# A change to a kernel

A Trainium2 kernel in raw Bass. Each change is traced through the code before it is run; then its result is given, and at the end why.

## The inputs

From the reference program:

~~~python
kernel_name = 'mk_sandwich_d1_jaxref_r8_ff4c01'
_drawn_inputs = setup_inputs
def setup_inputs(seed: int=0):
    np.random.seed(seed)
    _w = jnp.asarray
    def _L0_attn_setup():
        import jax, jax.numpy as jnp
        import numpy as np
        B, S, EMB = (2, 256, 512)
        NHEADS, KVHEADS, HEAD_D = (32, 8, 128)
        SPLITS = (NHEADS * HEAD_D, KVHEADS * HEAD_D, KVHEADS * HEAD_D)
        key = jax.random.key(seed)
        k1, k2, k3 = jax.random.split(key, 3)
        q = jax.random.normal(k1, (B, S, EMB), dtype=jnp.float32)
        w_qkv = jax.random.normal(k2, (sum(SPLITS), EMB), dtype=jnp.float32) * 0.02
        w_dense = jax.random.normal(k3, (EMB, NHEADS * HEAD_D), dtype=jnp.float32) * 0.02
        return {'q': q, 'w_qkv': w_qkv, 'w_dense': w_dense}
    _L0_attn_in = _L0_attn_setup()
    def _L0_ffn_setup():
        import jax, jax.numpy as jnp
        import numpy as np
        BS = 128
        FP8_MAX = 448.0
        def act_quant(x):
            T, K = x.shape
            xb = x.reshape(T, K // BS, BS)
            amax = jnp.max(jnp.abs(xb), axis=-1)
            scale = amax / FP8_MAX + 1e-12
            xq = (xb / scale[:, :, None]).reshape(T, K)
            return (xq, scale)
        def linear_dsv3(x, wq, w_scale):
            T, K = x.shape
            N = wq.shape[0]
            xq, xs = act_quant(x)
            xdq = (xq.reshape(T, K // BS, BS) * xs[:, :, None]).reshape(T, K)
            wdq = (wq.reshape(N // BS, BS, K // BS, BS) * w_scale[:, None, :, None]).reshape(N, K)
            return xdq @ wdq.T
        key = jax.random.key(seed)
        ks = jax.random.split(key, 4)
        DIM, INTER = (512, 1792)
        def make_qweight(k, n, m):
            w = jax.random.normal(k, (n, m), dtype=jnp.float32) * 0.02
            wb = w.reshape(n // BS, BS, m // BS, BS)
            amax = jnp.max(jnp.abs(wb), axis=(1, 3))
            scale = amax / FP8_MAX + 1e-12
            wq = (wb / scale[:, None, :, None]).reshape(n, m)
            return (wq, scale)
        x = jax.random.normal(ks[0], (2, 128, DIM), dtype=jnp.float32)
        w1, w1_scale = make_qweight(ks[1], INTER, DIM)
        w3, w3_scale = make_qweight(ks[2], INTER, DIM)
        w2, w2_scale = make_qweight(ks[3], DIM, INTER)
        return {'x': x, 'w1': w1, 'w1_scale': w1_scale, 'w3': w3, 'w3_scale': w3_scale, 'w2': w2, 'w2_scale': w2_scale}
    _L0_ffn_in = _L0_ffn_setup()
    _d = {'L0_attn_q': _L0_attn_in['q'], 'L0_attn_w_qkv': _L0_attn_in['w_qkv'], 'L0_attn_w_dense': _L0_attn_in['w_dense'], 'L0_ffn_w1': _L0_ffn_in['w1'], 'L0_ffn_w1_scale': _L0_ffn_in['w1_scale'], 'L0_ffn_w3': _L0_ffn_in['w3'], 'L0_ffn_w3_scale': _L0_ffn_in['w3_scale'], 'L0_ffn_w2': _L0_ffn_in['w2'], 'L0_ffn_w2_scale': _L0_ffn_in['w2_scale']}
    _x0 = _d['L0_attn_q']
    _d['L0_attn_q'] = jax.random.normal(jax.random.fold_in(jax.random.key(seed), 1), (1, 1024, 512), dtype=_x0.dtype)
    del _x0
    return _d
def setup_inputs(seed=0):
    import zlib
    import numpy as np
    out = dict(_drawn_inputs(seed))
    spreads = {}
    factors = {}
    for name, (base, spread) in spreads.items():
        noise = np.random.default_rng([zlib.crc32(name.encode()), seed]).standard_normal(out[name].shape)
        drawn = base * np.exp(spread * noise) if base else spread * noise
        out[name] = jnp.asarray(drawn.astype(out[name].dtype))
    for name, factor in factors.items():
        out[name] = (out[name] * factor).astype(out[name].dtype)
    return out
~~~

## The kernel

This version passes the check below. Parts that the changes do not touch are left out, as marked.

~~~python
from contextlib import ExitStack
import concourse.bass as bass
from concourse import mybir
F32 = mybir.dt.float32
F32R = mybir.dt.float32r
ALU = mybir.AluOpType
ACT = mybir.ActivationFunctionType
AXX = mybir.AxisListType.X
P = 128
BANK = 512
KB = 1024
NEG = -1.0e38
EPS = 1e-5
FP8_MAX = 448.0
SCALE_FLOOR = 1e-12
def sandwich_kernel(nc, x, w_v, w_qk, w_dense, w_up, w_down, s_up, s_down, out):
    S, D = x.shape
    G, HG = w_dense.shape[0], w_dense.shape[2]
    KT = D // P
    NT = S // P
    C = w_up.shape[0]
    CW = w_up.shape[3] // 2
    CB = CW // P
    SCALE = float(P) ** -0.5
    TPB = BANK // P
    T = G * NT
# ... lines 27 to 30 left out
    ORDER = [t for a in range(NT // 2) for t in (NT // 2 - 1 - a, NT - 1 - a)]
# ... lines 32 to 35 left out
    def quad_heads(q):
        if q < G // 2:
            return ("k", q), ("k", G // 2 + q)
        r, head = (q - G // 2) // HG, (q - G // 2) % HG
        return ("q", 2 * r * HG + head), ("q", (2 * r + 1) * HG + head)
# ... lines 41 to 63 stand in the diff
            items += [("Y", t - 1, head) for head in shares[h]]
            if h == 2 and t + 2 < T:
# ... lines 66 to 97 stand in the diff
        return P if (i + 1) * P > BANK and (i + 1) * P % BANK == P else 0
    with ExitStack() as ctx:
        base = -(-nc.sbuf_base // 64) * 64
        def at(name, kb, shape, dt=F32):
            return nc.alloc_sbuf_tensor_at(name, shape, dt, offset=base + int(kb * KB))
        def sem(name):
            return ctx.enter_context(nc.semaphore(name))
        PARTS = ("hi", "lo")
# ... lines 106 to 113 left out
        raw = [at(f"raw{e}", 134 + 8 * e, [P, KT, BANK]) for e in range(2)]
        wv = [at(f"wv_{p}", 150 + 16 * n, [P, KT, 2 * BANK], F32R) for n, p in enumerate(PARTS)]
        xt = at("xt", 182, [P, NT, D])
# ... lines 117 to 122 left out
        kT = [[at(f"kT{e}_{p}", (198, 76)[e] + 4 * n, [P, S], F32R) for n, p in enumerate(PARTS)] for e in range(2)]
        y = at("y", 84, [P, NT, D])
# ... lines 125 to 134 stand in the diff
        spare = [214 * KB]
        def small(name, shape):
            count = 1
            for n in shape[1:]:
                count *= n
            here = spare[0]
            spare[0] += -(-count * 4 // 32) * 32
            assert base + spare[0] <= 224 * KB
            return nc.alloc_sbuf_tensor_at(name, shape, F32, offset=base + here)
# ... lines 144 to 146 left out
        s_down_b = small("s_down_b", [P, s_down.shape[1]])
        negmax, lsum, rsum = (small(n, [P, HG]) for n in ("negmax", "lsum", "rsum"))
# ... lines 149 to 155 stand in the diff
        h_sb = mask[:, 2 * CW:4 * CW].rearrange("p (s c) -> p s c", s=2)
        v_scr = nc.dram_tensor("v_scr", [G, P, NT, P], F32, kind="Internal").ap()
        k_scr = nc.dram_tensor("k_scr", [G, P, S], F32, kind="Internal").ap()
        q_scr = nc.dram_tensor("q_scr", [G * HG, P, S], F32, kind="Internal").ap()
        psS = ctx.enter_context(nc.psum_tensor("psS", [P, 2, S], F32))
        psT = ctx.enter_context(nc.psum_tensor("psT", [P, 2, BANK], F32))
# ... lines 162 to 166 left out
        wv0_in = [sem(f"wv0_in{k}") for k in range(KT)]
# ... lines 168 to 173 left out
        wd_in, ffn_in, out_done, ffn_free = sem("wd_in"), sem("ffn_in"), sem("out_done"), sem("ffn_free")
        const_ready = sem("const_ready")
# ... lines 176 to 178 left out
        stat_x, rstd_x, offset_x, xn_ready = (sem(n) for n in ("stat_x", "rstd_x", "offset_x", "xn_ready"))
        x_full, x_hi, x_lo, x32_ready = (sem(n) for n in ("x_full", "x_hi", "x_lo", "x32_ready"))
        vu_full, vu_done = sem("vu_full"), sem("vu_done")
        tsum_ready, tf_hi, tf_lo = sem("tsum_ready"), sem("tf_hi"), sem("tf_lo")
        ssum_ready, wa_hi, wa_lo, ws_hi, ws_lo = (sem(n) for n in ("ssum_ready", "wa_hi", "wa_lo", "ws_hi", "ws_lo"))
        p_full, w_done, a_done = sem("p_full"), sem("w_done"), sem("a_done")
        q_hi, q_lo, kv_hi, kv_lo = (sem(n) for n in ("q_hi", "q_lo", "kv_hi", "kv_lo"))
# ... lines 186 to 193 stand in the diff
        scaled, up_ready, down_ready = sem("scaled"), sem("up_ready"), sem("down_ready")
        gu_full, g_done, h_made, h_step, h_scaled, h_ready = (sem(n) for n in ("gu_full", "g_done", "h_made", "h_step",
                                                                              "h_scaled", "h_ready"))
        ht_full, ht_hi, ht_done, d_full, d_done = (sem(n) for n in ("ht_full", "ht_hi", "ht_done", "d_full", "d_done"))
        z_ready, fin_ready, last_ready = sem("z_ready"), sem("fin_ready"), sem("last_ready")
        block = ctx.enter_context(nc.Block())
        def tile_of(t, i):
            return t[:, :, i * P:(i + 1) * P]
# ... lines 202 to 204 left out
        def restored(e, piece):
            if piece < 2:
# ... lines 207 to 212 stand in the diff
            (a_hi, a_lo), (b_hi, b_lo) = a, b
            return [(a_hi, b_hi), (a_hi, b_lo), (a_lo, b_hi)]
# ... lines 215 to 217 left out
        def _(sp):
            def load_x(i):
                sp.dma_start(xt[:, i, :], x[i * P:(i + 1) * P, :]).then_inc(x_in[i], 16)
# ... lines 221 to 224 left out
            def load_q(t):
                g, i = t // NT, ORDER[t % NT]
                sp.dma_start(qT[t % 3][1][:].bitcast(F32),
                             q_scr[g * HG:(g + 1) * HG, :, i * P:(i + 1) * P].transpose([1, 0, 2])).then_inc(q_in[t % 3], 16)
            def load_dense(g):
                sp.dma_start(raw_wd[:], w_dense[g]).then_inc(wd_in, 16)
            def load_half(n):
# ... lines 232 to 238 stand in the diff
                load_x(i)
            for table, source in ((s_up_b, s_up), (s_down_b, s_down)):
                sp.dma_start(table[:], source.broadcast_to([P, source.shape[1]])).then_inc(scales_in, 16)
# ... lines 242 to 274 left out
            for t in range(3, T):
# ... lines 276 to 278 left out
                if n == 4 and g + 1 < G:
                    if g >= 1:
                        sp.wait_ge(o_full, g * NT)
# ... lines 282 to 295 stand in the diff
                sp.dma_start(raw_down[:], w_down[c]).then_inc(ffn_in, 16)
            for s, i in enumerate(ORDER):
# ... lines 298 to 303 left out
        @block.gpsimd
        def _(pool):
# ... lines 306 to 312 stand in the diff
                pool.wait_ge(wv_hi, f * KT + k + 1)
                cols = slice(f * BANK, (f + 1) * BANK)
                low(wv[1][:, k, cols], raw[f][:, k, :], wv[0][:, k, cols]).then_inc(wv_lo_pool, 1)
# ... lines 316 to 344 left out
            def split_dense(g, h):
# ... lines 346 to 349 left out
                hi, lo = (t[:, h, :] for t in wd[g % 2])
# ... lines 351 to 353 left out
            def norm_head(t, h):
                pool.wait_ge(r_done, softmax_count(t, h))
                cols = (ORDER[t % NT] + 1) * P
                nc.gpsimd.tensor_scalar(probs[:, h, 0:cols], probs[:, h, 0:cols], rsum[:, h:h + 1], 1.0,
# ... lines 358 to 366 stand in the diff
                    table, col, n, done = s_down_b, c * (CB * D // P) + (k - KT) * (D // P), D // P, down_ready
                blocks = source.rearrange("p (n c) -> p n c", c=P)
                scales = table[:, bass.ds(col, n)].unsqueeze(2).broadcast_to([P, n, P])
# ... lines 370 to 386 left out
            def quantise_hidden(n, slot):
                pool.wait_ge(h_scaled, n + 1)
                quantise(h_sb[:, slot, :], hs[:, slot, :], hr[:, slot, :], h_ready)
            def quantise_tile(s):
                pool.wait_ge(scaled, s + 1)
                quantise(y[:, ORDER[s], :], qs[:, s % 2, :], qr[:, s % 2, :], xn1_ready)
            def feed_forward_chunk(c, slot, following):
                for i in range(NT):
# ... lines 395 to 403 left out
                    elif i >= 2:
                        finish(i - 2)
            def finish(s):
                if s < NT:
                    inverse_root(rstd, mv, s, stat_fin, rstd_fin)
                if s >= 1:
                    i = ORDER[s - 1]
                    pool.wait_ge(z_ready, s)
                    nc.gpsimd.tensor_tensor(x1[:, i, :], x1[:, i, :], y[:, i, :], ALU.add).then_inc(fin_ready, 1)
            nc.gpsimd.memset(half[:], -0.5).then_inc(const_ready, 1)
            nc.gpsimd.memset(ident[:], 0.0).then_inc(const_ready, 1)
            pool.wait_ge(const_ready, 2)
            nc.gpsimd.affine_select(out=ident[:], in_=ident[:], compare_op=ALU.not_equal, fill=1.0, base=0,
                                    pattern=[[-1, P]], channel_multiplier=1).then_inc(const_ready, 1)
# ... lines 418 to 451 left out
            for kind, *args in ATTENTION:
# ... lines 453 to 461 left out
                elif kind == "W":
                    if args == [0]:
                        pool.wait_ge(scales_in, 32)
# ... lines 465 to 491 stand in the diff
            feed_forward_chunk(C - 2, 1, True)
            feed_forward_chunk(C - 1, 0, False)
            for s in (NT - 2, NT - 1):
                finish(s)
        @block.scalar
        def _(act):
            def normalise_x(i):
                act.wait_ge(offset_x, i + 1)
                nc.scalar.activation(xt[:, i, :], xt[:, i, :], ACT.Identity, bias=nmean[:, i:i + 1],
                                     scale=rstd[:, i:i + 1]).then_inc(xn_ready, 1)
# ... lines 502 to 507 left out
            def hi_of_x(i):
                act.wait_ge(x_full, i + 1)
                bank = psS[:, i % 4 // 2, i % 2 * BANK:(i % 2 + 1) * BANK]
                nc.scalar.copy(x_rows(xf[0], i), bank.rearrange("p (k c) -> p k c", c=P)).then_inc(x_hi, 1)
# ... lines 512 to 535 left out
            def restore_q(t):
                act.wait_ge(q_in[t % 3], 16 * (t // 3 + 1))
                hi, lo = (u[:] for u in qT[t % 3])
                nc.scalar.copy(hi, lo.bitcast(F32)).then_inc(q_hi, 1)
            def hi_of_turn(item):
                dst = turned(item)[0]
                act.wait_ge(t_full, TURN[item] + 1)
                src = psT[:, TURN[item] % 2, 0:dst.shape[1] * P].rearrange("p (a b) -> p a b", b=P)
                nc.scalar.copy(dst, src).then_inc(t_hi, 1)
            def exponentials(t, h):
                act.wait_ge(s_done, softmax_count(t, h))
# ... lines 547 to 586 stand in the diff
            for u in range(UNITS):
                if u + 2 < NT:
# ... lines 589 to 627 left out
                    restore_q(FIRST_Q[q])
            exponentials(0, 2)
# ... lines 630 to 636 stand in the diff
                elif kind == "RKV":
                    restore_kv(*args)
                elif kind == "RQ":
                    restore_q(*args)
# ... lines 641 to 668 stand in the diff
            def link(instruction):
                own[0] += 1
                instruction.then_inc(own_step, 1)
# ... lines 672 to 694 stand in the diff
                lo_part(x_rows(xf[1], i), bank.rearrange("p (k c) -> p k c", c=P), x_rows(xf[0], i)).then_inc(x_lo, 1)
            def values_weight(k):
# ... lines 697 to 725 left out
            def lo_of_turn(item):
                hi, lo = turned(item)
                dve.wait_ge(t_hi, TURN[item] + 1)
                src = psT[:, TURN[item] % 2, 0:lo.shape[1] * P].rearrange("p (a b) -> p a b", b=P)
                lo_part(lo, src, hi).then_inc(t_done, 1)
            def add_projection(t):
                dve.wait_ge(y_full, t + 1)
                tile = y[:, ORDER[t % NT], :]
                if t < NT:
                    nc.vector.tensor_copy(tile, psY).then_inc(y_done, 1)
                else:
# ... lines 737 to 751 stand in the diff
            def block_scale(scale, mx):
                return nc.vector.tensor_scalar(scale, mx, 1.0 / FP8_MAX, SCALE_FLOOR, ALU.mult, ALU.add)
            def tile_scales(s):
                slot = s % 2
                dve.wait_ge(x1n_ready, s + 1)
                if s >= 2:
                    dve.wait_ge(xn1_ready, s - 1)
# ... lines 759 to 768 stand in the diff
                                        ALU.mult).then_inc(h_made, 1)
                dve.wait_ge(h_made, n + 1)
                block_max(h_sb[:, slot, :], hmax[:, slot, :]).then_inc(h_step, 1)
                dve.wait_ge(h_step, 2 * n + 1)
                block_scale(hs[:, slot, :], hmax[:, slot, :]).then_inc(h_step, 1)
                dve.wait_ge(h_step, 2 * n + 2)
                nc.vector.reciprocal(hr[:, slot, :], hs[:, slot, :]).then_inc(h_scaled, 1)
            def lo_of_hidden(n, slot):
                dve.wait_ge(ht_hi, n + 1)
                lo_part(hT[1][:, slot, :], psS[:, slot, BANK:BANK + CW], hT[0][:, slot, :]).then_inc(ht_done, 1)
            def add_down(n, s, first):
                dve.wait_ge(d_full, n + 1)
                tile, bank = y[:, ORDER[s], :], psOY[:, s % 2, :]
                if first:
                    nc.vector.tensor_copy(tile, bank).then_inc(d_done, 1)
                else:
                    nc.vector.tensor_tensor(tile, bank, tile, ALU.add).then_inc(d_done, 1)
# ... lines 786 to 803 left out
            for q in range(QUADS):
# ... lines 805 to 841 left out
                nc.vector.tensor_tensor(cA[:, BANK:S], quad_bank[3], u2[:], ALU.add).then_inc(w_done, 1)
            inverse_sum(0, 2)
# ... lines 844 to 851 stand in the diff
                    inverse_sum(*args)
                elif kind == "A":
                    add_projection(*args)
# ... lines 855 to 904 stand in the diff
            for m in range(2 * NT):
                feed_forward_step((C - 2) * NT + m, m)
# ... lines 907 to 917 stand in the diff
                terms = [t for lhs, rhs in pieces for t in split_passes(lhs, rhs)]
                for k, (a, b) in enumerate(terms):
                    last = nc.tensor.matmul(dst, a, b, start=(start and k == 0), stop=(stop and k == len(terms) - 1),
                                            skip_group_check=resumed)
                return last
            def turn_tile(bank, src):
                for m in range(KT):
                    last = nc.tensor.transpose(bank[:, m * P:(m + 1) * P], src[:, m * P:(m + 1) * P], ident[:])
                return last
            def warm(count):
                for _ in range(count):
                    nc.tensor.transpose(psS[:, 1, BANK:BANK + P], ident[:], ident[:])
# ... lines 930 to 1025 left out
            def output_share(t, h):
                if h == 0:
                    pe.wait_ge(o_done, t + 1)
                    if t == 0:
                        pe.wait_ge(w_done, 5 * QUADS)
                    else:
                        pe.wait_ge(y_done, t)
                    if t % NT == 0:
                        pe.wait_ge(wd_ready, (t // NT + 1) * HG)
                terms = split_passes([u[:, h * P:(h + 1) * P] for u in oT], [u[:, h, :] for u in wd[t // NT % 2]])
                for k, (a, b) in enumerate(terms):
# ... lines 1037 to 1047 stand in the diff
                product(psS[:, slot, 0:BANK], [([t[:, m, i * P:(i + 1) * P] for t in xn1T], [t[:, m, :] for t in up])
                                               for m in range(KT)]).then_inc(gu_full, 1)
            def turn_hidden(n, slot):
                pe.wait_ge(h_ready, n + 1)
                if not isinstance(n, int) or n >= 2:
                    pe.wait_ge(ht_done, n - 1)
                for m in range(CB):
                    last = nc.tensor.transpose(psS[:, slot, BANK + m * P:BANK + (m + 1) * P],
                                               h_sb[:, slot, m * P:(m + 1) * P], ident[:])
                last.then_inc(ht_full, 1)
            def down(n, slot, weights):
                pe.wait_ge(ht_done, n + 1)
                if not isinstance(n, int) or n >= 2:
                    pe.wait_ge(d_done, n - 1)
                product(psOY[:, slot, :], [([t[:, slot, m * P:(m + 1) * P] for t in hT],
# ... lines 1063 to 1071 stand in the diff
                    turn_x(u + 2)
            for q in range(QUADS):
# ... lines 1074 to 1077 left out
            for item in ATTENTION:
# ... lines 1079 to 1081 left out
                elif kind == "P":
                    turn_probs(item)
                elif kind == "PV":
# ... lines 1085 to 1110 stand in the diff
                    parity = (m // NT + 1) % 2
                    if m % NT == 0:
                        pe.wait_ge(up_ready, (2 * KT) * r + (2 + m // NT) * KT)
# ... lines 1114 to 1121 left out
def kernel(L0_attn_q, L0_attn_w_qkv, L0_attn_w_dense, L0_ffn_w1, L0_ffn_w1_scale, L0_ffn_w3, L0_ffn_w3_scale,
# ... lines 1123 to 1127 left out
    S, D = x.shape
    KT, G, HG, C = D // P, 8, 4, 7
# ... lines 1130 to 1134 left out
    w_v = columns(qkv[nq + nkv:]).reshape(P, KT, 2, G * P // 2).transpose(2, 0, 1, 3)
# ... lines 1136 to 1143 left out
    F = w1.shape[0]
    CW = F // C
    CB = CW // P
    w_up = np.concatenate([a.reshape(C, CW, KT, P).transpose(0, 3, 2, 1) for a in (w1, w3)], axis=3)
# ... lines 1148 to 1152 left out
    arrays, args = {}, []
# ... lines 1154 to 1161 left out
~~~

## The check

Each version is built for the chip and then run in the instruction-level simulator with its race detector on. The run must end, and the outputs must be finite and agree with the reference within bounds. A version can fail by a data race, a semaphore race, a deadlock, NaN or inf, wrong values, a read of memory that it has not written, or a refusal by the build. The simulator fills memory that was never written with NaN and refuses most reads of bytes that still belong to an earlier tile.

## Change 1, to the kernel above

~~~diff
--- before.py
+++ after.py
@@ -41,23 +41,17 @@
     VALUES = ([(i, 0) for i in range(NT)] + [(i, 1) for i in range(NT // 2, NT)] + [(i, 1) for i in range(NT // 2)])
     def p_banks(t):
         return (ORDER[t % NT] + TPB) // TPB
-    NORMS = [[("center_y", 2), ("scales", 4)], [("norm_y", 2)], [("center_x1", 3), ("residual", 2)],
-             [("norm_x1", 3), ("stat_x1", 2)]]
     PIECES_KV = 4
     def step_items(t):
-        s, g, items, following, two = t % NT, t // NT, [], t < T - 1, p_banks(t) == 2
+        s, g, items, two = t % NT, t // NT, [], p_banks(t) == 2
         last = g == G - 1
         if t == 0:
             shares = [[], [], [], []]
-        elif not two:
-            shares = [[], [0], [1], [2, 3]]
         else:
-            shares = [[], [0], [1], []] if following else [[], [0, 1], [], [2]]
-        exps = [("E", t + 1, h) for h in range(HG) if following]
+            shares = [[], [0], [1], []] if two else [[], [0], [1], [2, 3]]
+        exps = [("E", t + 1, h) for h in range(HG)]
         for h in range(HG):
-            items.append(("P", t, 0, h))
-            if following:
-                items.append(("S", t + 1, h))
+            items += [("P", t, 0, h), ("S", t + 1, h)]
             if h >= 1:
                 items += exps[:1]
                 del exps[:1]
@@ -66,32 +60,47 @@
                 items.append(("RQ", t + 2))
             if not last and s in (4, 5) and h % 2:
                 items.append(("RKV", g + 1, (s - 4) * 2 + h // 2))
-            if last:
-                items += [(kind, s - lag) for kind, lag in NORMS[h] if s >= lag]
+            if last and s >= 2:
+                items += [[("NY", s - 2)], [("RX", s - 2)], [], [("OX", s - 2)]][h]
+            if last and s >= 3 and h == 1:
+                items.append(("X1", s - 3))
         if two:
-            if following:
-                items += [("P", t, 1, 0), *exps, ("Y", t - 1, 2), ("P", t, 1, 1), ("Y", t - 1, 3),
-                          ("P", t, 1, 2), ("PV", t, 0), ("P", t, 1, 3), ("PV", t, 1)]
-            else:
-                items += [("P", t, 1, 0), ("Y", t - 1, 3), ("P", t, 1, 1), ("P", t, 1, 2), ("PV", t, 0), ("PV", t, 1),
-                          ("P", t, 1, 3)]
-        items += exps if not two else []
+            items += [("P", t, 1, 0), *exps, ("Y", t - 1, 2), ("P", t, 1, 1), ("Y", t - 1, 3),
+                      ("P", t, 1, 2), ("PV", t, 0), ("P", t, 1, 3), ("PV", t, 1)]
+        else:
+            items += exps
         if t >= 1:
             items.append(("A", t - 1))
-        if last:
-            if 1 <= s <= KT or s >= NT - CB:
-                items.append(("W", s - 1 if s <= KT else KT + s - (NT - CB)))
-            items += [(kind, s - lag) for kind, lag in (("stat_y", 1), ("root_y", 1), ("root_x1", 2), ("quantise", 4))
-                      if s >= lag]
-        elif s in (4, 6):
+        if last and s >= 1:
+            items.append(("SY", s - 1))
+        if last and s >= 2:
+            items += [("NX", s - 2), ("QX", s - 2)]
+        if g == G - 2 and s < KT:
+            items.append(("W", s))
+        if last and 2 <= s < 2 + CB:
+            items.append(("W", KT + s - 2))
+        if not last and s in (4, 6):
             items.append(("D", g + 1, (s - 4) // 2))
         items += [("PV", t, j) for j in range(2 if two else 0, ORDER[s] + 1)]
         items.append(("O", t))
+        if last and s >= 1:
+            items.append(("OY", s - 1))
         return items
-    ATTENTION = [item for t in range(T) for item in step_items(t)]
-    TURN = {item: k for k, item in enumerate(item for item in ATTENTION if item[0] == "P")}
-    T_ATT = len(TURN)
-    assert T_ATT % 2 == 0
+    def end_items():
+        t = T - 1
+        assert ORDER[NT - 1] == TPB and C >= 2
+        return [("P", t, 0, 0), ("NY", 5), ("GU", 0), ("Y", t - 1, 0), ("P", t, 0, 1), ("RX", 5), ("Y", t - 1, 1),
+                ("P", t, 0, 2), ("H", 0), ("Y", t - 1, 2), ("P", t, 0, 3), ("OX", 5), ("Y", t - 1, 3), ("A", t - 1),
+                ("X1", 4), ("NX", 5), ("P", t, 1, 0), ("SY", 6), ("P", t, 1, 1), ("QX", 5), ("PV", t, 0),
+                ("P", t, 1, 2), ("PV", t, 1), ("P", t, 1, 3), ("OY", 6), ("GU", 1), ("PV", t, 2), ("NY", 6),
+                ("PV", t, 3), ("PV", t, 4), ("O", t), ("RX", 6), ("TH", 0), ("GU", 2), ("H", 1),
+                *(("Y", t, h) for h in range(HG)), ("A", t), ("SY", 7), ("OX", 6), ("NX", 6), ("TH", 1), ("X1", 5),
+                ("GU", 3), ("QX", 6), ("H", 2), ("OY", 7), ("NY", 7), ("DN", 0), ("TH", 2), ("W1", 0), ("GU", 4),
+                ("RX", 7), ("H", 3), ("DN", 1), ("TH", 3), ("X1", 6), ("W1", 1), ("GU", 5), ("OX", 7), ("NX", 7),
+                ("H", 4), ("DN", 2), ("QX", 7), ("TH", 4), ("W1", 2), ("GU", 6), ("H", 5), ("DN", 3), ("TH", 5),
+                ("W1", 3), ("X1", 7), ("DN", 4), ("GU", 7), ("H", 6), ("DN", 5), ("TH", 6), ("W1", 4), ("H", 7), ("W1", 5)]
+    ATTENTION = [item for t in range(T - 1) for item in step_items(t)] + end_items()
+    TURN = {item: k for k, item in enumerate(item for item in ATTENTION if item[0] in ("P", "X1"))}
     def softmax_count(t, h):
         return t * HG + h + 1
     def score_offset(i):
@@ -125,10 +134,11 @@
         qT = [[at(f"qT{e}_{p}", 150 + 4 * e + 2 * n, [P, HG, P], F32R) for n, p in enumerate(PARTS)] for e in range(3)]
         raw_wd = at("raw_wd", 134, [P, HG, D])
         xn1T = [at(f"xn1T_{p}", 100 + 16 * n, [P, KT, S], F32R) for n, p in enumerate(PARTS)]
+        raw_up0 = at("raw_up0", 100, [P, KT, 2 * CW])
         raw_up = at("raw_up", 134, [P, KT, 2 * CW])
         raw_down = at("raw_down", 142, [P, CB, D])
         hT = [at(f"hT_{p}", 146 + 2 * n, [P, 2, CW], F32R) for n, p in enumerate(PARTS)]
-        up_w = [[at(f"up{e}_{p}", (162, 0)[e] + 8 * n, [P, KT, 2 * CW], F32R) for n, p in enumerate(PARTS)]
+        up_w = [[at(f"up{e}_{p}", (162, 56)[e] + 8 * n, [P, KT, 2 * CW], F32R) for n, p in enumerate(PARTS)]
                 for e in range(2)]
         down_w = [at(f"down_{p}", 182 + 8 * n, [P, 2 * CB, D], F32R) for n, p in enumerate(PARTS)]
         x1 = at("x1", 198, [P, NT, D])
@@ -149,7 +159,7 @@
         st = small("st", [P, 2, 6])
         mv, mv1 = small("mv", [P, NT, 2]), small("mv1", [P, NT, 2])
         rstd, rstd1, nmean, nmean1 = (small(n, [P, NT]) for n in ("rstd", "rstd1", "nmean", "nmean1"))
-        half = small("half", [P, 1])
+        half = small("half", [P, 2])
         amax, qs, qr = (small(n, [P, 2, KT]) for n in ("amax", "qs", "qr"))
         hmax, hs, hr = (small(n, [P, 2, CB]) for n in ("hmax", "hs", "hr"))
         g_sb = mask[:, 0:2 * CW].rearrange("p (s c) -> p s c", s=2)
@@ -186,8 +196,8 @@
         wd_ready = sem("wd_ready")
         stat_y, stat_x1, stat_fin = (sem(f"stat_{n}") for n in ("y", "x1", "fin"))
         rstd_fin, rstd_y, rstd_x1 = sem("rstd_fin"), sem("rstd_y"), sem("rstd_x1")
-        centered, yn_ready, x1n_ready, own_step, xn1_ready = (sem(n) for n in ("centered", "yn_ready", "x1n_ready",
-                                                                              "own_step", "xn1_ready"))
+        offset_y, offset_x1, offset_fin = (sem(f"offset_{n}") for n in ("y", "x1", "fin"))
+        yn_ready, x1n_ready, own_step, xn1_ready = (sem(n) for n in ("yn_ready", "x1n_ready", "own_step", "xn1_ready"))
         t_full, t_hi, t_done = sem("t_full"), sem("t_hi"), sem("t_done")
         s_full, s_done, e_done, r_done, p_ready = (sem(n) for n in ("s_full", "s_done", "e_done", "r_done", "p_ready"))
         o_full, o_hi, o_done, y_full, y_done = (sem(n) for n in ("o_full", "o_hi", "o_done", "y_full", "y_done"))
@@ -207,6 +217,8 @@
                 return [t[:, piece * BANK:(piece + 1) * BANK] for t in kT[e]]
             return [t[:, (piece - 2) * TPB:(piece - 1) * TPB, :] for t in v[e]]
         def turned(item):
+            if item[0] == "X1":
+                return [tile_of(u, ORDER[item[1]]) for u in xn1T]
             _, t, b, h = item
             return [u[:, b * TPB:min((b + 1) * TPB, ORDER[t % NT] + 1), h * P:(h + 1) * P] for u in pT]
         def split_passes(a, b):
@@ -232,7 +244,15 @@
                 if n >= 2:
                     sp.wait_ge(wa_lo, 3 * (n - 1))
                 sp.dma_start(raw[n % 2][:], w_qk[n]).then_inc(raw_in[n % 2], 16)
-            for i in range(5):
+            def load_values_weight(k):
+                sp.dma_start(raw[0][:, k, :], w_v[0, :, k, :]).then_inc(wv0_in[k], 16)
+            load_x(0)
+            load_values_weight(0)
+            load_values_weight(1)
+            load_x(1)
+            load_values_weight(2)
+            load_values_weight(3)
+            for i in range(2, 5):
                 load_x(i)
             sp.dma_start(raw[1][:], w_v[1]).then_inc(wv1_in, 16)
             for i in range(5, NT):
@@ -282,14 +302,14 @@
                     load_kv(g + 1)
                     sp.wait_ge(wd_ready, (g + 1) * HG)
                     load_dense(g + 1)
-                if t == T - NT + 2:
-                    sp.wait_ge(wd_ready, G * HG)
-                    sp.dma_start(raw_up[:], w_up[0]).then_inc(ffn_in, 16)
+                if t == T - 2 * NT:
+                    sp.dma_start(raw_up0[:], w_up[0]).then_inc(ffn_in, 16)
                     sp.dma_start(raw_down[:], w_down[0]).then_inc(ffn_in, 16)
                 if t == T - NT + 3:
                     sp.wait_ge(o_full, (G - 1) * NT)
                     for i in ORDER:
                         sp.dma_start(x1[:, i, :], x[i * P:(i + 1) * P, :]).then_inc(x_in[i], 16)
+            sp.wait_ge(wd_ready, G * HG)
             with sp.Fori(1, C) as c:
                 sp.wait_ge(ffn_free, c)
                 sp.dma_start(raw_up[:], w_up[c]).then_inc(ffn_in, 16)
@@ -306,7 +326,7 @@
             PIECES = KT + CB
             def inverse_root(rs, means, i, stat, done):
                 pool.wait_ge(stat, i + 1)
-                nc.gpsimd.tensor_tensor(rs[:, i:i + 1], means[:, i, 1:2], half[:], ALU.pow).then_inc(done, 1)
+                nc.gpsimd.tensor_tensor(rs[:, i:i + 1], means[:, i, 1:2], half[:, 0:1], ALU.pow).then_inc(done, 1)
             def low(dst, source, hi):
                 return nc.gpsimd.tensor_tensor(dst, source, hi.bitcast(F32), ALU.subtract)
             def values_weight(f, k):
@@ -358,9 +378,9 @@
                                         ALU.mult, ALU.mult).then_inc(p_ready, 1)
             def wait_apart():
                 pool.sem_inc(pool_passed, 1)
-            def prepare(c, slot, k):
+            def prepare(c, slot, k, up=raw_up):
                 if k < KT:
-                    source, (hi, lo) = raw_up[:, k, :], [t[:, k, :] for t in up_w[slot]]
+                    source, (hi, lo) = up[:, k, :], [t[:, k, :] for t in up_w[slot]]
                     table, col, n, done = s_up_b, c * (KT * 2 * CB) + k * 2 * CB, 2 * CB, up_ready
                 else:
                     source, (hi, lo) = raw_down[:, k - KT, :], [t[:, slot * CB + k - KT, :] for t in down_w]
@@ -465,27 +485,20 @@
                         pool.wait_ge(ffn_in, 32)
                     if args == [KT]:
                         pool.wait_ge(y_full, (G - 1) * NT)
-                    prepare(0, 0, *args)
-                elif kind == "root_y":
+                    prepare(0, 0, *args, raw_up0)
+                elif kind == "SY":
                     inverse_root(rstd, mv, *args, stat_y, rstd_y)
-                elif kind == "root_x1":
+                elif kind == "RX":
                     inverse_root(rstd1, mv1, *args, stat_x1, rstd_x1)
-                elif kind == "quantise":
+                elif kind == "QX":
                     quantise_tile(*args)
-            inverse_root(rstd, mv, NT - 1, stat_y, rstd_y)
-            quantise_tile(NT - 4)
-            inverse_root(rstd1, mv1, NT - 2, stat_x1, rstd_x1)
-            for n in range(NT):
-                quantise_hidden(n, n % 2)
-                if n < 3:
-                    quantise_tile(NT - 3 + n)
-                if n == 0:
-                    inverse_root(rstd1, mv1, NT - 1, stat_x1, rstd_x1)
-                if n == 1:
-                    pool.wait_ge(ffn_in, 64)
-                    pool.wait_ge(o_full, T)
-                if 1 <= n <= PIECES:
-                    prepare(1, 1, n - 1)
+                elif kind == "H":
+                    quantise_hidden(args[0], args[0] % 2)
+                elif kind == "W1":
+                    if args == [0]:
+                        pool.wait_ge(ffn_in, 64)
+                        pool.wait_ge(t_full, TURN["P", T - 1, 1, HG - 1] + 1)
+                    prepare(1, 1, *args)
             with pool.Fori(0, (C - 3) // 2) as r:
                 for e in range(2):
                     feed_forward_chunk(2 * r + 1 + e, (1 + e) % 2, True)
@@ -547,40 +560,33 @@
                 row = probs[:, h, 0:(ORDER[t % NT] + 1) * P]
                 nc.scalar.activation(row, row, ACT.Exp, bias=negmax[:, h:h + 1], scale=-1.0,
                                      accum_out=lsum[:, h:h + 1]).then_inc(e_done, 1)
-            def center(dst, src, negmean, s, stat):
-                act.wait_ge(stat, s + 1)
-                nc.scalar.activation(dst, src, ACT.Identity, bias=negmean[:, s:s + 1]).then_inc(centered, 1)
-            def norm(dst, rs, s, root, uses, done):
-                act.wait_ge(centered, uses)
-                act.wait_ge(root, s + 1)
-                nc.scalar.activation(dst, dst, ACT.Copy, scale=rs[:, s:s + 1]).then_inc(done, 1)
-            def norms(kind, s):
+            def norm_y(s):
                 tile = y[:, ORDER[s], :]
-                if kind == "center_y":
-                    center(tile, tile, nmean, s, stat_y)
-                elif kind == "norm_y":
-                    norm(tile, rstd, s, rstd_y, max(2 * s, 1), yn_ready)
-                elif kind == "center_x1":
-                    center(tile, x1[:, ORDER[s], :], nmean1, s, stat_x1)
-                elif kind == "norm_x1":
-                    norm(tile, rstd1, s, rstd_x1, min(2 * s + 3, 2 * NT), x1n_ready)
-            def hi_of_xn1(i):
-                act.wait_ge(t_full, T_ATT + i + 1)
-                nc.scalar.copy(tile_of(xn1T[0], ORDER[i]),
-                               psT[:, i % 2, :].rearrange("p (a b) -> p a b", b=P)).then_inc(t_hi, 1)
+                act.wait_ge(offset_y, s + 1)
+                nc.scalar.activation(tile, tile, ACT.Identity, bias=nmean[:, s:s + 1],
+                                     scale=rstd[:, s:s + 1]).then_inc(yn_ready, 1)
+            def norm_x1(s):
+                act.wait_ge(offset_x1, s + 1)
+                nc.scalar.activation(y[:, ORDER[s], :], x1[:, ORDER[s], :], ACT.Identity, bias=nmean1[:, s:s + 1],
+                                     scale=rstd1[:, s:s + 1]).then_inc(x1n_ready, 1)
+            def norm_fin(s):
+                tile = y[:, ORDER[s], :]
+                act.wait_ge(offset_fin, s + 1)
+                nc.scalar.activation(tile, tile, ACT.Identity, bias=nmean[:, s:s + 1],
+                                     scale=rstd[:, s:s + 1]).then_inc(z_ready, 1)
             def silu_gate(n, slot):
                 act.wait_ge(gu_full, n + 1)
                 nc.scalar.activation(g_sb[:, slot, :], psS[:, slot, 0:CW], ACT.Silu).then_inc(g_done, 1)
             def hi_of_hidden(n, slot):
                 act.wait_ge(ht_full, n + 1)
                 nc.scalar.copy(hT[0][:, slot, :], psS[:, slot, BANK:BANK + CW]).then_inc(ht_hi, 1)
-            for k in range(KT):
-                act.dma_start(raw[0][:, k, :], w_v[0, :, k, :]).then_inc(wv0_in[k], 16)
+            act.wait_ge(const_ready, 1)
+            nc.scalar.copy(half[:, 1:2], half[:, 0:1])
             values_weight(0, 0)
+            normalise_x(0)
             values_weight(0, 1)
-            normalise_x(0)
+            hi_of_x(0)
             values_weight(0, 2)
-            hi_of_x(0)
             values_weight(0, 3)
             normalise_x(1)
             hi_of_x(1)
@@ -630,7 +636,7 @@
             exponentials(0, 3)
             for item in ATTENTION:
                 kind, *args = item
-                if kind == "P":
+                if kind in ("P", "X1"):
                     hi_of_turn(item)
                 elif kind == "E":
                     exponentials(*args)
@@ -641,28 +647,28 @@
                 elif kind == "O":
                     act.wait_ge(o_full, args[0] + 1)
                     nc.scalar.copy(oT[0][:], psO).then_inc(o_hi, 1)
-                elif kind in ("center_y", "norm_y", "center_x1", "norm_x1"):
-                    norms(kind, *args)
-            for n in range(NT + 1):
-                if n >= 1:
-                    silu_gate(n - 1, (n - 1) % 2)
-                for i in ((0, 1) if n == 0 else (n + 1,)):
-                    if i < NT:
-                        hi_of_xn1(i)
-                if n < 2:
-                    norms("center_y", NT - 2 + n)
-                    norms("norm_y", NT - 2 + n)
-                if n < 3:
-                    norms("center_x1", NT - 3 + n)
-                    norms("norm_x1", NT - 3 + n)
-                if n >= 2:
-                    hi_of_hidden(n - 2, n % 2)
-            with act.Fori(0, (C - 1) // 2) as r:
+                elif kind == "NY":
+                    norm_y(*args)
+                elif kind == "NX":
+                    norm_x1(*args)
+                elif kind == "GU":
+                    silu_gate(args[0], args[0] % 2)
+                elif kind == "TH":
+                    hi_of_hidden(args[0], args[0] % 2)
+            with act.Fori(0, (C - 3) // 2) as r:
                 for m in range(2 * NT):
                     n = (2 * NT) * r + NT + m
                     silu_gate(n, m % 2)
                     hi_of_hidden(n - 1, (m - 1) % 2)
+            for m in range(2 * NT):
+                n = (C - 2) * NT + m
+                silu_gate(n, m % 2)
+                hi_of_hidden(n - 1, (m - 1) % 2)
+                if m - 3 >= NT:
+                    norm_fin(m - 3 - NT)
             hi_of_hidden(C * NT - 1, (C * NT - 1) % 2)
+            for s in range(NT - 3, NT):
+                norm_fin(s)
         @block.vector
         def _(dve):
             own = [0]
@@ -672,23 +678,19 @@
                 dve.wait_ge(own_step, own[0])
             def lo_part(dst, source, hi):
                 return nc.vector.tensor_tensor(dst, source, hi.bitcast(F32), ALU.subtract)
-            def statistics(src, s, means, done, negmean=None):
+            def statistics(src, s, means, done):
                 link(nc.vector.bn_stats(st[:, s % 2, :], src))
                 link(nc.vector.bn_aggr(means[:, s, :], st[:, s % 2, :]))
-                if negmean is not None:
-                    nc.vector.tensor_scalar(negmean[:, s:s + 1], means[:, s, 0:1], -1.0, None, ALU.mult)
                 nc.vector.tensor_scalar(means[:, s, 1:2], means[:, s, 1:2], EPS, None, ALU.add).then_inc(done, 1)
-            def normalise(dst, src, means, rs, s):
-                return nc.vector.tensor_scalar(dst, src, means[:, s, 0:1], rs[:, s:s + 1], ALU.subtract, ALU.mult)
+            def offset(negmean, means, rs, s, root, done):
+                dve.wait_ge(root, s + 1)
+                nc.vector.tensor_scalar(negmean[:, s:s + 1], means[:, s, 0:1], rs[:, s:s + 1], -1.0, ALU.mult,
+                                        ALU.mult).then_inc(done, 1)
             def x_statistics(i):
                 dve.wait_ge(x_in[i], 16)
-                link(nc.vector.bn_stats(st[:, i % 2, :], xt[:, i, :]))
-                link(nc.vector.bn_aggr(mv[:, i, :], st[:, i % 2, :]))
-                nc.vector.tensor_scalar(mv[:, i, 1:2], mv[:, i, 1:2], EPS, None, ALU.add).then_inc(stat_x, 1)
+                statistics(xt[:, i, :], i, mv, stat_x)
             def x_offset(i):
-                dve.wait_ge(rstd_x, i + 1)
-                nc.vector.tensor_scalar(nmean[:, i:i + 1], mv[:, i, 0:1], rstd[:, i:i + 1], -1.0, ALU.mult,
-                                        ALU.mult).then_inc(offset_x, 1)
+                offset(nmean, mv, rstd, i, rstd_x, offset_x)
             def lo_of_x(i):
                 dve.wait_ge(x_hi, i + 1)
                 bank = psS[:, i % 4 // 2, i % 2 * BANK:(i % 2 + 1) * BANK]
@@ -737,15 +739,13 @@
                     nc.vector.tensor_tensor(tile, psY, tile, ALU.add).then_inc(y_done, 1)
             def output_statistics(s):
                 dve.wait_ge(y_done, (G - 1) * NT + s + 1)
-                statistics(y[:, ORDER[s], :], s, mv, stat_y, nmean)
+                statistics(y[:, ORDER[s], :], s, mv, stat_y)
             def residual(s):
                 i = ORDER[s]
                 dve.wait_ge(x_in[i], 32)
                 dve.wait_ge(yn_ready, s + 1)
                 link(nc.vector.tensor_tensor(x1[:, i, :], x1[:, i, :], y[:, i, :], ALU.add))
-            def residual_statistics(s):
-                i = ORDER[s]
-                statistics(x1[:, i, :], s, mv1, stat_x1, nmean1)
+                statistics(x1[:, i, :], s, mv1, stat_x1)
             def block_max(src, mx):
                 return nc.vector.tensor_reduce(mx, src.rearrange("p (n c) -> p n c", c=P), AXX, ALU.max,
                                                apply_absolute_value=True)
@@ -759,10 +759,6 @@
                 link(block_max(y[:, ORDER[s], :], amax[:, slot, :]))
                 link(block_scale(qs[:, slot, :], amax[:, slot, :]))
                 nc.vector.reciprocal(qr[:, slot, :], qs[:, slot, :]).then_inc(scaled, 1)
-            def lo_of_xn1(i):
-                hi, lo = (tile_of(t, ORDER[i]) for t in xn1T)
-                dve.wait_ge(t_hi, T_ATT + i + 1)
-                lo_part(lo, psT[:, i % 2, :].rearrange("p (a b) -> p a b", b=P), hi).then_inc(t_done, 1)
             def make_hidden(n, slot):
                 dve.wait_ge(g_done, n + 1)
                 nc.vector.tensor_tensor(h_sb[:, slot, :], psS[:, slot, CW:2 * CW], g_sb[:, slot, :],
@@ -844,8 +840,10 @@
             inverse_sum(0, 3)
             for item in ATTENTION:
                 kind, *args = item
-                if kind == "P":
+                if kind in ("P", "X1"):
                     lo_of_turn(item)
+                    if kind == "X1" and args[0] >= NT - 2:
+                        link(nc.vector.memset(y[:, ORDER[args[0]], :], 0.0))
                 elif kind == "S":
                     masked_max(*args)
                 elif kind == "E":
@@ -855,50 +853,31 @@
                 elif kind == "O":
                     dve.wait_ge(o_hi, args[0] + 1)
                     lo_part(oT[1][:], psO, oT[0][:]).then_inc(o_done, 1)
-                elif kind == "stat_y":
+                elif kind == "SY":
                     output_statistics(*args)
-                elif kind == "residual":
+                elif kind == "OY":
+                    offset(nmean, mv, rstd, *args, rstd_y, offset_y)
+                elif kind == "RX":
                     residual(*args)
-                elif kind == "stat_x1":
-                    residual_statistics(*args)
-                elif kind == "scales":
+                elif kind == "OX":
+                    offset(nmean1, mv1, rstd1, *args, rstd_x1, offset_x1)
+                elif kind == "QX":
                     tile_scales(*args)
-            for n in range(NT + 1):
-                if n >= 1:
-                    make_hidden(n - 1, (n - 1) % 2)
-                for i in ((0, 1) if n == 0 else (n + 1,)):
-                    if i < NT:
-                        lo_of_xn1(i)
-                    if NT - 2 <= i < NT:
-                        link(nc.vector.memset(y[:, ORDER[i], :], 0.0))
-                if n == 0:
-                    add_projection(T - 1)
-                    output_statistics(NT - 1)
-                if n >= 2:
-                    lo_of_hidden(n - 2, n % 2)
-                if n < 4:
-                    tile_scales(NT - 4 + n)
-                if n < 2:
-                    residual(NT - 2 + n)
-                    residual_statistics(NT - 2 + n)
-                if n >= 3:
-                    add_down(n - 3, n - 3, True)
+                elif kind == "H":
+                    make_hidden(args[0], args[0] % 2)
+                elif kind == "TH":
+                    lo_of_hidden(args[0], args[0] % 2)
+                elif kind == "DN":
+                    add_down(args[0], args[0], True)
             def feed_forward_step(n, m):
                 make_hidden(n, m % 2)
                 lo_of_hidden(n - 1, (m - 1) % 2)
                 add_down(n - 2, (m - 2) % NT, False)
-            def finish(s):
-                if s < NT:
-                    dve.wait_ge(d_done, (C - 1) * NT + s + 1)
-                    statistics(y[:, ORDER[s], :], s, mv, stat_fin)
-                if s >= 1:
-                    tile = y[:, ORDER[s - 1], :]
-                    dve.wait_ge(rstd_fin, s)
-                    normalise(tile, tile, mv, rstd, s - 1).then_inc(z_ready, 1)
-                if s == NT:
-                    dve.wait_ge(z_ready, NT)
-                    nc.vector.tensor_tensor(x1[:, ORDER[s - 1], :], x1[:, ORDER[s - 1], :], tile,
-                                            ALU.add).then_inc(last_ready, 1)
+            def finish_statistics(s):
+                dve.wait_ge(d_done, (C - 1) * NT + s + 1)
+                statistics(y[:, ORDER[s], :], s, mv, stat_fin)
+            def finish_offset(s):
+                offset(nmean, mv, rstd, s, rstd_fin, offset_fin)
             with dve.Fori(0, (C - 3) // 2) as r:
                 for m in range(2 * NT):
                     feed_forward_step((2 * NT) * r + NT + m, m)
@@ -907,11 +886,19 @@
                 if m == 2 * NT - 1:
                     lo_of_hidden(C * NT - 1, 1)
                 if m - 2 >= NT:
-                    finish(m - 2 - NT)
-            for s in (NT - 2, NT - 1):
-                add_down((C - 1) * NT + s, s, False)
-                finish(s)
-            finish(NT)
+                    finish_statistics(m - 2 - NT)
+                if m - 3 >= NT:
+                    finish_offset(m - 3 - NT)
+            add_down((C - 1) * NT + NT - 2, NT - 2, False)
+            finish_statistics(NT - 2)
+            finish_offset(NT - 3)
+            add_down((C - 1) * NT + NT - 1, NT - 1, False)
+            finish_statistics(NT - 1)
+            finish_offset(NT - 2)
+            finish_offset(NT - 1)
+            i = ORDER[NT - 1]
+            dve.wait_ge(z_ready, NT)
+            nc.vector.tensor_tensor(x1[:, i, :], x1[:, i, :], y[:, i, :], ALU.add).then_inc(last_ready, 1)
         @block.tensor
         def _(pe):
             def product(dst, pieces, start=True, stop=True, resumed=False):
@@ -1037,11 +1024,11 @@
                     last = nc.tensor.matmul(psY, a, b, start=(h == 0 and k == 0), stop=(h == HG - 1 and k == 2))
                 if h == HG - 1:
                     last.then_inc(y_full, 1)
-            def turn_xn1(i):
-                if i >= 0:
-                    pe.wait_ge(t_done, T_ATT + i - 1)
-                pe.wait_ge(xn1_ready, i + 1)
-                turn_tile(psT[:, i % 2, :], y[:, ORDER[i], :]).then_inc(t_full, 1)
+            def turn_xn1(item):
+                s, turn = item[1], TURN[item]
+                pe.wait_ge(t_done, turn - 1)
+                pe.wait_ge(xn1_ready, s + 1)
+                turn_tile(psT[:, turn % 2, :], y[:, ORDER[s], :]).then_inc(t_full, 1)
             def gate_up(n, slot, i, up):
                 if not isinstance(n, int) or n >= 2:
                     pe.wait_ge(h_made, n - 1)
@@ -1063,9 +1050,9 @@
                                             [t[:, weights * CB + m, :] for t in down_w])
                                            for m in range(CB)]).then_inc(d_full, 1)
             pe.wait_ge(const_ready, 3)
-            warm(24)
+            warm(30)
             turn_x(0)
-            warm(8)
+            warm(10)
             for u in range(UNITS):
                 values(u)
                 if u + 2 < NT:
@@ -1085,26 +1072,23 @@
                     weighted_values(*args)
                 elif kind == "Y":
                     output_share(*args)
-            for n in range(NT + 1):
-                if n >= 1:
-                    if n == 1:
+                elif kind == "X1":
+                    turn_xn1(item)
+                elif kind == "GU":
+                    if args == [0]:
                         pe.wait_ge(up_ready, KT)
                         pe.wait_ge(s_done, T * HG)
-                    pe.wait_ge(t_done, T_ATT + n)
-                    gate_up(n - 1, (n - 1) % 2, ORDER[n - 1], up_w[0])
-                for i in ((0, 1) if n == 0 else (n + 1,)):
-                    if i < NT:
-                        turn_xn1(i)
-                if n == 0:
-                    for h in range(HG):
-                        output_share(T - 1, h)
-                if n >= 3:
-                    if n == 3:
+                    pe.wait_ge(t_done, TURN["X1", args[0]] + 1)
+                    gate_up(args[0], args[0] % 2, ORDER[args[0]], up_w[0])
+                elif kind == "TH":
+                    turn_hidden(args[0], args[0] % 2)
+                elif kind == "DN":
+                    if args == [0]:
                         pe.wait_ge(down_ready, CB)
+                        pe.wait_ge(o_done, T)
+                    elif args == [1]:
                         pe.wait_ge(y_done, T)
-                    down(n - 3, (n - 3) % 2, 0)
-                if n >= 2:
-                    turn_hidden(n - 2, n % 2)
+                    down(args[0], args[0] % 2, 0)
             with pe.Fori(0, (C - 1) // 2) as r:
                 for m in range(2 * NT):
                     n = (2 * NT) * r + NT + m
~~~

### Trace

1. Hunks in order.
   - Schedule: `NORMS` goes, `step_items` is rebuilt, `end_items` is new, and `TURN` now counts X1 items.
   - Buffers: `raw_up0` at 100 KiB, `up_w[1]` moved from 0 to 56, `half` becomes [P, 2].
   - Semaphores: `centered` goes; `offset_y/x1/fin` arrive. `turned` handles X1.
   - SP: first weights and x loads reordered; chunk 0 loads at t = 48; the `wd_ready` wait moves below the loop.
   - Pool: `prepare` takes `up`; the tail loop becomes items.
   - ACT: fused norms, a copy in `half`, startup order, `norm_fin`.
   - DVE: `offset`, merged `residual`, `finish` split.
   - PE: `turn_xn1` by TURN, warm counts, tail as items.

2. Coverage of items. With NT = 8, ORDER is 3,7,2,6,1,5,0,4, so ORDER[7] = 4 = TPB and the assertion holds. In the last group s = 3..6 gives X1 0..3 and the end gives 4..7. SY and OY give 0..5, then 6,7. NY, RX, OX, NX and QX give 0..4, then 5..7. GU and H give 0..7, TH 0..6, DN 0..5, W1 0..5. The loops resume at n = 8 with `hi_of_hidden(n - 1)` = 7 and `add_down(n - 2)` = 6. No index is lost or repeated. Dropping `following` is safe because `step_items` only runs to t = 62.

3. Can the shared list deadlock, some wait needing a later item?
   - `step_items` chain: OY(s-2) ends step s-1, before NY(s-2). RX follows NY, OX follows RX, NX follows OX, QX follows NX, and X1 comes one step later.
   - End list: OY 6 follows SY 6, X1 5 follows QX 5, X1 6 follows QX 6, X1 7 follows QX 7.
   - GU 2 needs `h_made` 1, and H 0 is earlier. GU 7 needs 6, and H 5 is earlier.
   - DN 0 needs `ht_done` 1, `down_ready` 2 and `o_done` 64; TH 0, W 4/5 and O 63 precede it. DN 1 needs `y_done` 64; A 63 precedes.
   Every printed dependence points backwards.

4. psT slots. X1 waits `t_done` >= turn - 1, so turn k reuses bank k % 2 only after turn k - 2 is drained by DVE. ACT and DVE use the same `TURN[item] % 2`. For X1 the destination is [P, 4, 128], so the source span is 512 columns, one bank. Mixed P and X1 turns keep alternating; this closes.

5. psS, h_sb and hT reuse. GU 0 waits `s_done` 256, so scores and `mask` are finished before banks and `g_sb` are taken.
   Does H n overwrite `h_sb` while PE still turns TH n-2? On PE, TH 0 precedes GU 2, TH 1 GU 3, TH 2 GU 4, TH 3 GU 5, TH 4 GU 6, TH 5 GU 7; H waits `g_done`, which follows GU. The Trainium skill's tensor page says MATMULs start and complete in program order, so `gu_full` covers the earlier turn.
   For `hT`, DN 0 precedes TH 2, DN 1 TH 3, DN 2 TH 4, DN 3 TH 5, DN 4 TH 6, and DN 5 precedes the loop's TH 7.
   TH writes column BANK, a different bank from GU of the same slot.

6. y tiles. `add_down(n, n, True)` overwrites y tile n after `d_full`, which is behind X1 n on PE. Tiles 6 and 7 are zeroed after `lo_of_turn`, whose `t_hi` follows `t_full`; their first additions are `add_down(6, 6, False)` and 7 in the loop. `norm_x1` writes y after DVE's residual read, since `offset_x1` follows it.

7. `raw_up0` is 4·512·4 bytes = 8 KiB, 100 to 108, just past y (84 to 100). It is loaded at t = 48, read by W 0..3 at t = 48..51, after `ffn_in` 32. X1 0 writes `xn1T` there at t = 59, behind `xn1_ready`, which Pool raises after those pieces. Earlier tenants of 100..132 are in omitted allocations. The earlier tenant of 162..178 in the printed lines is `wv`; the earlier version wrote that range at s = 1 of group 7 with no wait on `wd[1]`, so `wd[1]` cannot be there.

8. `up_w[1]` at 56..72 is written by W1 0 after `t_full` reaches the count of ("P", 63, 1, 3). That is a wait for the last probability transpose, which matches the 16 KiB `probs` lying there, though its address is not printed. Its 16 KiB end below kT1 at 76. `raw_up` at 134 is loaded after `wd_ready` 32 and `ffn_free` 1, so `raw_wd` has been consumed; W1 waits `ffn_in` 64.

9. Statistics reuse. `nmean` is rewritten at the finish after `yn_ready` was waited for in `residual`; `rstd` is rewritten by Pool only after `stat_fin`; `mv` after `rstd_y` was waited for in OY. `offset` passes [P, 1] scalars, as x's normalisation did. The bias and scale of the fused Identity are both [P, 1] pointers, which the Trainium skill's ScalarE page allows.

10. Finish loop. At m = 11 DVE does `finish_statistics(1)`, then `finish_offset(0)`, needing `rstd_fin` 1 from Pool `finish(0)`, which needs only `stat_fin` 1. Pool `finish(1)` takes its root before waiting `z_ready` 1, and ACT gives that after offset 0. At the tail, `finish_offset(6)` needs `finish(6)`, reached after `z_ready` 5 from `norm_fin(4)` at m = 15. `finish_offset(7)` needs the root in `finish(7)`, reached after `z_ready` 6 from `norm_fin(5)`. No cycle. ACT covers n = 8..39, then 40..55.

11. Startup. `half[:]` is memset whole before `const_ready` 1; ACT writes column 1 and Pool reads column 0, so they are disjoint. Each `wv0_in[k]` has one DMA. `normalise_x(0)` now precedes `values_weight(0, 1)`: it would hang only if DVE or Pool waited for `wv_hi` 2 before offset 0. Those call orders are omitted, so this stays open. `warm(10)` writes the bank of x tile 3, not of tile 0.

12. Weighing. No printed line shows a fault. The riskiest new access is W1's write over 56..72, closed by `pool.wait_ge(t_full, TURN["P", T - 1, 1, HG - 1] + 1)`. The remaining doubts are omitted addresses and the startup order. The forecast is a pass.

Verdict before the run: it passes the check (chance of passing: 77 in 100).

### Result

The version deadlocked.

~~~text
DeadlockException: Deadlock detected!
simulate(): machine quiescent with 28 timeline(s) still parked — deadlock:
  core 0 I-15112: parked on SemWait { wait: SyncWait { sync_type: semaphore, id: 201, ant_name: Some("ht_done"), wait_mode: sem_ge_imm, wait_value: Some(56), wait_reg: None }, receive_overhead_ns: 12 }
  core 0 I-2198: parked on SemWait { wait: SyncWait { sync_type: semaphore, id: 166, ant_name: Some("stat_fin"), wait_mode: sem_ge_imm, wait_value: Some(6), wait_reg: None }, receive_overhead_ns: 35 }
  core 0 I-4396: parked on SemWait { wait: SyncWait { sync_type: semaphore, id: 172, ant_name: Some("offset_fin"), wait_mode: sem_ge_imm, wait_value: Some(5), wait_reg: None }, receive_overhead_ns: 8 }
[cut]
~~~

## Trying a fix

The message, cut after three waits, shows `ht_done` 56, `stat_fin` 6 and `offset_fin` 5. They fit `down(55)` on PE, Pool's root in `finish(5)` and ACT's `norm_fin(4)`. At m = 15 DVE calls `lo_of_hidden(55)` before `finish_statistics(5)` and `finish_offset(4)`. That call needs `ht_hi` 56, but ACT's `hi_of_hidden(55)` stands below its loop, behind the new `norm_fin(4)` of m = 15, which needs `offset_fin` 5 from `finish_offset(4)`. ACT and DVE wait for each other; PE and Pool wait behind DVE. The added `norm_fin(m - 3 - NT)` set it off, and step 10 missed this edge. A repair can put `hi_of_hidden(55)` ahead of `norm_fin(4)`. Moving the ACT call keeps DVE's order. At m = 11 to 14 the needed `hi_of_hidden(n - 1)` already comes first.

~~~diff
--- before.py
+++ after.py
@@ -665,7 +665,8 @@
                 silu_gate(n, m % 2)
                 hi_of_hidden(n - 1, (m - 1) % 2)
+                if m == 2 * NT - 1:
+                    hi_of_hidden(C * NT - 1, (C * NT - 1) % 2)
                 if m - 3 >= NT:
                     norm_fin(m - 3 - NT)
-            hi_of_hidden(C * NT - 1, (C * NT - 1) % 2)
             for s in range(NT - 3, NT):
                 norm_fin(s)
~~~

`hi_of_hidden(55)` needs `ht_full` 56, which rests on `silu_gate(55)` and `make_hidden(55)`, both earlier. DVE then reaches `finish_statistics(5)` and `finish_offset(4)`; `rstd_fin` 5 needs only `stat_fin` 5, given at m = 14. `norm_fin(4)` and the tail follow without a cycle. No count or address changes. What remains is a fault in the last tiles' finish that the stop hid, or wrong values, which are compared only at the end. A pass is likely. Chance of passing: 88 in 100.

The patched version passed the check.

The run confirms that the cycle is gone and that no second fault was behind it; the patched version was not run on a chip. The patch cures the fault and keeps the change whole, giving up only `norm_fin(4)` ahead of the last hidden tile's copy. The forecast's "needs only `stat_fin` 5" is false: in Pool's stream `finish(3)` first waits for `z_ready` 3, from `norm_fin(2)` at m = 13. The forecast also rests on left-out lines: `ht_full` 56 passes through Pool's `quantise_hidden(55)` and PE's `turn_hidden(55)`, and the places of these calls in the last chunk are not printed.

## Why change 1 failed

The rule comes from the code: each engine's stream meets its waits in program order, so an increment placed behind a wait cannot help to satisfy that wait. The Trainium skill's architecture page gives each engine its own instruction stream, synchronised only by semaphores, so a chip would hang too (not run). Before the change, ACT's last hidden copy had no final normalisation ahead of it.

The trace in hindsight. Step 10 went wrong. It states "`norm_fin(4)` at m = 15" and then "No cycle", having followed only the root and `z_ready` chain between Pool, DVE and ACT. It never set the last hidden tile's handoff against the new waits.

Two printed lines should have been read together: DVE's `if m == 2 * NT - 1:` with its `lo_of_hidden(C * NT - 1, 1)`, and ACT's `hi_of_hidden(C * NT - 1, (C * NT - 1) % 2)` below its loop.

In the first passing kernel the same DVE line was safe, because the final normalisation ran on DVE (`normalise(tile, tile, mv, rstd, s - 1)`) and ACT's printed loop had no wait on the final statistics.

Step 12's "No printed line shows a fault" falls with it, and so does its statement that the remaining doubts are omitted addresses and the startup order. Step 3's finding covers only the shared item list, not these loops. The startup doubt in step 11 was not the failure: the patched version passes with that order unchanged.

To carry over. When a change puts a new wait into an engine's stream, follow what must happen before that wait is met, on every engine involved, and check that none of it stands behind the wait. In a software-pipelined loop this takes in the last trip and the epilogue instructions, and the older handoffs as well as the new chain.
